# Shared on-chip state moved into a class, semaphore groups made named tuples, and the bf16 identity and causal masks produced on the chip from fp32 constants

A Trainium2 kernel in raw Bass, reviewed for correctness before it was run.

## The reference

~~~python
import numpy as np
import jax
import jax.numpy as jnp
def _softmax(x, axis=-1):
    return jax.nn.softmax(x, axis=axis)
def _gelu(x):
    return jax.nn.gelu(x, approximate=True)
def _silu(x):
    return jax.nn.silu(x)
def _sigmoid(x):
    return jax.nn.sigmoid(x)
def _layernorm(x, axis=-1, eps=1e-05):
    m = jnp.mean(x, axis=axis, keepdims=True)
    v = jnp.var(x, axis=axis, keepdims=True)
    return (x - m) / jnp.sqrt(v + eps)
def _scatter_add(tgt, idx, src, axis=0):
    return tgt.at[idx].add(src)
def _segment_sum(src, seg, n):
    return jax.ops.segment_sum(src, seg, n)
kernel_name = 'mk_seq_postln_d2_jaxref_r4_043220'
def setup_inputs(seed: int=0):
    np.random.seed(seed)
    _w = jnp.asarray
    def _L0_attn_setup():
        import jax, jax.numpy as jnp
        import numpy as np
        D_MODEL = 256
        LN_EPS = 1e-05
        DEN_EPS = 1e-06
        def _layer_norm(x, g, b):
            mu = jnp.mean(x, axis=-1, keepdims=True)
            var = jnp.mean(jnp.square(x - mu), axis=-1, keepdims=True)
            return (x - mu) * jax.lax.rsqrt(var + LN_EPS) * g + b
        key = jax.random.key(seed)
        ks = jax.random.split(key, 7)
        s = 1.0 / np.sqrt(D_MODEL)
        x = jax.random.normal(ks[0], (4, 512, D_MODEL), dtype=jnp.float32)
        qkv_w = jax.random.uniform(ks[1], (D_MODEL, 3 * D_MODEL), jnp.float32, -s, s)
        qkv_b = jax.random.uniform(ks[2], (3 * D_MODEL,), jnp.float32, -s, s)
        gate_w = jax.random.uniform(ks[3], (D_MODEL, D_MODEL), jnp.float32, -s, s)
        gate_b = jax.random.uniform(ks[4], (D_MODEL,), jnp.float32, -s, s)
        ln_g = jnp.ones((D_MODEL,), jnp.float32)
        ln_b = jnp.zeros((D_MODEL,), jnp.float32)
        return {'x': x, 'qkv_w': qkv_w, 'qkv_b': qkv_b, 'gate_w': gate_w, 'gate_b': gate_b, 'ln_g': ln_g, 'ln_b': ln_b}
    _L0_attn_in = _L0_attn_setup()
    def _L0_ffn_setup():
        import jax, jax.numpy as jnp
        import numpy as np
        B, N, DIM = (2, 512, 256)
        HEADS, DIM_HEAD, EXPERTS = (8, 64, 8)
        SCALE = DIM_HEAD ** (-0.5)
        key = jax.random.key(seed)
        ks = jax.random.split(key, 6)
        dim_inner = HEADS * DIM_HEAD
        return {'x': jax.random.normal(ks[0], (B, N, DIM), jnp.float32), 'w_q': jax.random.normal(ks[1], (DIM, dim_inner), jnp.float32) * 0.02, 'w_k': jax.random.normal(ks[2], (DIM, dim_inner), jnp.float32) * 0.02, 'w_gate': jax.random.normal(ks[3], (DIM, HEADS * EXPERTS), jnp.float32) * 0.02, 'value_experts': jax.random.normal(ks[4], (EXPERTS, HEADS, DIM, DIM_HEAD), jnp.float32) * 0.02, 'output_experts': jax.random.normal(ks[5], (EXPERTS, HEADS, DIM_HEAD, DIM), jnp.float32) * 0.02}
    _L0_ffn_in = _L0_ffn_setup()
    def _L1_attn_setup():
        import jax, jax.numpy as jnp
        import numpy as np
        NUM_HEADS = 16
        LN_EPS = 1e-05
        def _gelu(x):
            return jax.nn.gelu(x, approximate=False)
        key = jax.random.key(seed)
        ks = jax.random.split(key, 12)
        B, S, E = (2, 512, 256)
        H = E // 2
        s = lambda fan_in: 1.0 / np.sqrt(fan_in)
        inp = {'x': jax.random.normal(ks[0], (B, S, E), jnp.float32), 'Wq': jax.random.normal(ks[1], (E, E), jnp.float32) * s(E), 'bq': jnp.zeros((E,), jnp.float32), 'Wk': jax.random.normal(ks[2], (E, E), jnp.float32) * s(E), 'bk': jnp.zeros((E,), jnp.float32), 'Wv': jax.random.normal(ks[3], (E, E), jnp.float32) * s(E), 'bv': jnp.zeros((E,), jnp.float32), 'Wo': jax.random.normal(ks[4], (E, E), jnp.float32) * s(E), 'bo': jnp.zeros((E,), jnp.float32), 'dp_w1': jax.random.normal(ks[5], (E, H), jnp.float32) * s(E), 'dp_b1': jnp.zeros((H,), jnp.float32), 'ln_g': jnp.ones((H,), jnp.float32), 'ln_b': jnp.zeros((H,), jnp.float32), 'dp_w2': jax.random.normal(ks[6], (H, 1), jnp.float32) * s(H), 'dp_b2': jnp.zeros((1,), jnp.float32), 'g_w1': jax.random.normal(ks[7], (1, 16), jnp.float32), 'g_b1': jnp.zeros((16,), jnp.float32), 'g_w2': jax.random.normal(ks[8], (16, 1), jnp.float32) * s(16), 'g_b2': jnp.zeros((1,), jnp.float32)}
        return inp
    _L1_attn_in = _L1_attn_setup()
    def _L1_ffn_setup():
        import jax, jax.numpy as jnp
        import numpy as np
        D_IN, D_HID = (256, 1024)
        def _ternary(key, shape):
            return jax.random.randint(key, shape, -1, 2).astype(jnp.float32)
        def _tlin(x, w, s):
            return jnp.einsum('bsi,oi->bso', x, w) * s
        key = jax.random.key(seed)
        ks = jax.random.split(key, 12)
        inv = lambda fan: 1.0 / np.sqrt(fan).astype(np.float32)
        return {'x': jax.random.normal(ks[0], (4, 512, D_IN), dtype=jnp.float32), 'w1_w': _ternary(ks[1], (D_HID, D_IN)), 'w1_s': jax.random.uniform(ks[2], (D_HID,), dtype=jnp.float32) * inv(D_IN), 'w2_w': _ternary(ks[3], (D_HID, D_IN)), 'w2_s': jax.random.uniform(ks[4], (D_HID,), dtype=jnp.float32) * inv(D_IN), 'h1_w': _ternary(ks[5], (D_HID, D_HID)), 'h1_s': jax.random.uniform(ks[6], (D_HID,), dtype=jnp.float32) * inv(D_HID), 'h2_w': _ternary(ks[7], (D_HID, D_HID)), 'h2_s': jax.random.uniform(ks[8], (D_HID,), dtype=jnp.float32) * inv(D_HID), 'w3_w': _ternary(ks[9], (D_IN, D_HID)), 'w3_s': jax.random.uniform(ks[10], (D_IN,), dtype=jnp.float32) * inv(D_HID)}
    _L1_ffn_in = _L1_ffn_setup()
    _d = {'L0_attn_x': _L0_attn_in['x'], 'L0_attn_qkv_w': _L0_attn_in['qkv_w'], 'L0_attn_qkv_b': _L0_attn_in['qkv_b'], 'L0_attn_gate_w': _L0_attn_in['gate_w'], 'L0_attn_gate_b': _L0_attn_in['gate_b'], 'L0_attn_ln_g': _L0_attn_in['ln_g'], 'L0_attn_ln_b': _L0_attn_in['ln_b'], 'L0_ffn_w_q': _L0_ffn_in['w_q'], 'L0_ffn_w_k': _L0_ffn_in['w_k'], 'L0_ffn_w_gate': _L0_ffn_in['w_gate'], 'L0_ffn_value_experts': _L0_ffn_in['value_experts'], 'L0_ffn_output_experts': _L0_ffn_in['output_experts'], 'L1_attn_Wq': _L1_attn_in['Wq'], 'L1_attn_bq': _L1_attn_in['bq'], 'L1_attn_Wk': _L1_attn_in['Wk'], 'L1_attn_bk': _L1_attn_in['bk'], 'L1_attn_Wv': _L1_attn_in['Wv'], 'L1_attn_bv': _L1_attn_in['bv'], 'L1_attn_Wo': _L1_attn_in['Wo'], 'L1_attn_bo': _L1_attn_in['bo'], 'L1_attn_dp_w1': _L1_attn_in['dp_w1'], 'L1_attn_dp_b1': _L1_attn_in['dp_b1'], 'L1_attn_ln_g': _L1_attn_in['ln_g'], 'L1_attn_ln_b': _L1_attn_in['ln_b'], 'L1_attn_dp_w2': _L1_attn_in['dp_w2'], 'L1_attn_dp_b2': _L1_attn_in['dp_b2'], 'L1_attn_g_w1': _L1_attn_in['g_w1'], 'L1_attn_g_b1': _L1_attn_in['g_b1'], 'L1_attn_g_w2': _L1_attn_in['g_w2'], 'L1_attn_g_b2': _L1_attn_in['g_b2'], 'L1_ffn_w1_w': _L1_ffn_in['w1_w'], 'L1_ffn_w1_s': _L1_ffn_in['w1_s'], 'L1_ffn_w2_w': _L1_ffn_in['w2_w'], 'L1_ffn_w2_s': _L1_ffn_in['w2_s'], 'L1_ffn_h1_w': _L1_ffn_in['h1_w'], 'L1_ffn_h1_s': _L1_ffn_in['h1_s'], 'L1_ffn_h2_w': _L1_ffn_in['h2_w'], 'L1_ffn_h2_s': _L1_ffn_in['h2_s'], 'L1_ffn_w3_w': _L1_ffn_in['w3_w'], 'L1_ffn_w3_s': _L1_ffn_in['w3_s']}
    _x0 = _d['L0_attn_x']
    _d['L0_attn_x'] = jax.random.normal(jax.random.fold_in(jax.random.key(seed), 1), (4, 1024, 256), dtype=_x0.dtype)
    del _x0
    return _d
def reference(L0_attn_x, L0_attn_qkv_w, L0_attn_qkv_b, L0_attn_gate_w, L0_attn_gate_b, L0_attn_ln_g, L0_attn_ln_b, L0_ffn_w_q, L0_ffn_w_k, L0_ffn_w_gate, L0_ffn_value_experts, L0_ffn_output_experts, L1_attn_Wq, L1_attn_bq, L1_attn_Wk, L1_attn_bk, L1_attn_Wv, L1_attn_bv, L1_attn_Wo, L1_attn_bo, L1_attn_dp_w1, L1_attn_dp_b1, L1_attn_ln_g, L1_attn_ln_b, L1_attn_dp_w2, L1_attn_dp_b2, L1_attn_g_w1, L1_attn_g_b1, L1_attn_g_w2, L1_attn_g_b2, L1_ffn_w1_w, L1_ffn_w1_s, L1_ffn_w2_w, L1_ffn_w2_s, L1_ffn_h1_w, L1_ffn_h1_s, L1_ffn_h2_w, L1_ffn_h2_s, L1_ffn_w3_w, L1_ffn_w3_s):
    def _L0_attn_ref(x, qkv_w, qkv_b, gate_w, gate_b, ln_g, ln_b):
        import jax, jax.numpy as jnp
        import numpy as np
        D_MODEL = 256
        LN_EPS = 1e-05
        DEN_EPS = 1e-06
        def _layer_norm(x, g, b):
            mu = jnp.mean(x, axis=-1, keepdims=True)
            var = jnp.mean(jnp.square(x - mu), axis=-1, keepdims=True)
            return (x - mu) * jax.lax.rsqrt(var + LN_EPS) * g + b
        B, T, D = x.shape
        xn = _layer_norm(x, ln_g, ln_b)
        qkv = xn @ qkv_w + qkv_b
        q, k, v = jnp.split(qkv, 3, axis=-1)
        gate = jax.nn.sigmoid(xn @ gate_w + gate_b)
        k = k * gate
        q = jax.nn.elu(q) + 1.0
        k = jax.nn.elu(k) + 1.0
        attn = jnp.einsum('btd,bsd->bts', q, k)
        mask = jnp.tril(jnp.ones((T, T), dtype=attn.dtype))
        attn = attn * mask
        out_num = jnp.einsum('bts,bsd->btd', attn, v)
        k_cumsum = jnp.cumsum(k, axis=1)
        out_den = jnp.sum(q * k_cumsum, axis=-1, keepdims=True) + DEN_EPS
        return out_num / out_den
    def _L0_ffn_ref(x, w_q, w_k, w_gate, value_experts, output_experts):
        import jax, jax.numpy as jnp
        import numpy as np
        B, N, DIM = (2, 512, 256)
        HEADS, DIM_HEAD, EXPERTS = (8, 64, 8)
        SCALE = DIM_HEAD ** (-0.5)
        b, n, _ = x.shape
        q = (x @ w_q).reshape(b, n, HEADS, DIM_HEAD).transpose(0, 2, 1, 3)
        k = (x @ w_k).reshape(b, n, HEADS, DIM_HEAD).transpose(0, 2, 1, 3)
        gates = jax.nn.sigmoid((x @ w_gate).reshape(b, n, HEADS, EXPERTS).transpose(0, 2, 1, 3))
        sel = jnp.argmax(gates, axis=-1)
        gm = jax.nn.one_hot(sel, EXPERTS, dtype=x.dtype) * gates
        values = jnp.einsum('bhne,ehdk,bnd->bhnk', gm, value_experts, x)
        sim = jnp.einsum('bhid,bhjd->bhij', q * SCALE, k)
        causal_mask = jnp.triu(jnp.ones((n, n), dtype=bool), 1)
        sim = jnp.where(causal_mask, jnp.finfo(sim.dtype).min, sim)
        attn = jax.nn.softmax(sim, axis=-1)
        out = jnp.einsum('bhij,bhjk->bhik', attn, values)
        out = jnp.einsum('bhne,ehkd,bhnk->bhnd', gm, output_experts, out)
        return out.sum(axis=1)
    def _L1_attn_ref(x, Wq, bq, Wk, bk, Wv, bv, Wo, bo, dp_w1, dp_b1, ln_g, ln_b, dp_w2, dp_b2, g_w1, g_b1, g_w2, g_b2):
        import jax, jax.numpy as jnp
        import numpy as np
        NUM_HEADS = 16
        LN_EPS = 1e-05
        def _gelu(x):
            return jax.nn.gelu(x, approximate=False)
        B, S, E = x.shape
        Hn = NUM_HEADS
        Dh = E // Hn
        scale = Dh ** (-0.5)
        Q = (x @ Wq + bq).reshape(B, S, Hn, Dh)
        K = (x @ Wk + bk).reshape(B, S, Hn, Dh)
        V = (x @ Wv + bv).reshape(B, S, Hn, Dh)
        logits = jnp.einsum('bqhd,bkhd->bhqk', Q, K) * scale
        causal = jnp.tril(jnp.ones((S, S), bool))
        logits = jnp.where(causal, logits, -jnp.inf)
        attn = jax.nn.softmax(logits, axis=-1)
        h = x @ dp_w1 + dp_b1
        mu = h.mean(-1, keepdims=True)
        var = ((h - mu) ** 2).mean(-1, keepdims=True)
        h = (h - mu) / jnp.sqrt(var + LN_EPS) * ln_g + ln_b
        drift = (_gelu(h) @ dp_w2 + dp_b2)[..., 0]
        g = _gelu(drift[..., None] * g_w1[0] + g_b1)
        gate = jnp.tanh(g @ g_w2 + g_b2)[..., 0]
        gated = attn * gate[:, None, None, :]
        out = jnp.einsum('bhqk,bkhd->bqhd', gated, V).reshape(B, S, E)
        return out @ Wo + bo
    def _L1_ffn_ref(x, w1_w, w1_s, w2_w, w2_s, h1_w, h1_s, h2_w, h2_s, w3_w, w3_s):
        import jax, jax.numpy as jnp
        import numpy as np
        D_IN, D_HID = (256, 1024)
        def _ternary(key, shape):
            return jax.random.randint(key, shape, -1, 2).astype(jnp.float32)
        def _tlin(x, w, s):
            return jnp.einsum('bsi,oi->bso', x, w) * s
        h = jax.nn.silu(_tlin(x, w1_w, w1_s)) * _tlin(x, w2_w, w2_s)
        h = jax.nn.gelu(_tlin(h, h1_w, h1_s), approximate=False)
        h = jax.nn.gelu(_tlin(h, h2_w, h2_s), approximate=False)
        return _tlin(h, w3_w, w3_s)
    x = L0_attn_x
    x = _layernorm(x + _L0_attn_ref(x, L0_attn_qkv_w, L0_attn_qkv_b, L0_attn_gate_w, L0_attn_gate_b, L0_attn_ln_g, L0_attn_ln_b), axis=-1)
    x = _layernorm(x + _L0_ffn_ref(x, L0_ffn_w_q, L0_ffn_w_k, L0_ffn_w_gate, L0_ffn_value_experts, L0_ffn_output_experts), axis=-1)
    x = _layernorm(x + _L1_attn_ref(x, L1_attn_Wq, L1_attn_bq, L1_attn_Wk, L1_attn_bk, L1_attn_Wv, L1_attn_bv, L1_attn_Wo, L1_attn_bo, L1_attn_dp_w1, L1_attn_dp_b1, L1_attn_ln_g, L1_attn_ln_b, L1_attn_dp_w2, L1_attn_dp_b2, L1_attn_g_w1, L1_attn_g_b1, L1_attn_g_w2, L1_attn_g_b2), axis=-1)
    x = _layernorm(x + _L1_ffn_ref(x, L1_ffn_w1_w, L1_ffn_w1_s, L1_ffn_w2_w, L1_ffn_w2_s, L1_ffn_h1_w, L1_ffn_h1_s, L1_ffn_h2_w, L1_ffn_h2_s, L1_ffn_w3_w, L1_ffn_w3_s), axis=-1)
    return x
_drawn_inputs = setup_inputs
def setup_inputs(seed=0):
    import zlib
    import numpy as np
    out = dict(_drawn_inputs(seed))
    spreads = {'L0_attn_ln_g': (1.0, 0.6),
     'L0_attn_ln_b': (0.0, 0.1),
     'L1_attn_bq': (0.0, 0.8),
     'L1_attn_bk': (0.0, 2.0),
     'L1_attn_bv': (0.0, 0.8),
     'L1_attn_bo': (0.0, 0.1),
     'L1_attn_dp_b1': (0.0, 0.8),
     'L1_attn_ln_g': (1.0, 0.6),
     'L1_attn_ln_b': (0.0, 0.8),
     'L1_attn_g_b1': (0.0, 0.411)}
    factors = {'L0_attn_gate_w': 8.0,
     'L0_attn_gate_b': 21.663,
     'L0_ffn_w_q': 8.0,
     'L0_ffn_w_k': 8.0,
     'L0_ffn_w_gate': 8.0,
     'L0_ffn_value_experts': 8.0,
     'L0_ffn_output_experts': 8.0,
     'L1_attn_Wq': 4.0,
     'L1_attn_Wk': 3.945,
     'L1_attn_Wv': 2.674,
     'L1_attn_g_w1': 4.078,
     'L1_ffn_w1_w': 8.0,
     'L1_ffn_w1_s': 8.0,
     'L1_ffn_w2_w': 8.0,
     'L1_ffn_w2_s': 8.0,
     'L1_ffn_h1_w': 8.0,
     'L1_ffn_h1_s': 8.0,
     'L1_ffn_h2_w': 8.0,
     'L1_ffn_h2_s': 8.0,
     'L1_ffn_w3_w': 8.0,
     'L1_ffn_w3_s': 8.0}
    for name, (base, spread) in spreads.items():
        noise = np.random.default_rng([zlib.crc32(name.encode()), seed]).standard_normal(out[name].shape)
        drawn = base * np.exp(spread * noise) if base else spread * noise
        out[name] = jnp.asarray(drawn.astype(out[name].dtype))
    for name, factor in factors.items():
        out[name] = (out[name] * factor).astype(out[name].dtype)
    return out
~~~

## The kernel before

This version passed the check below.

Parts that the change does not touch are left out, as marked.

~~~python
from contextlib import ExitStack
from types import SimpleNamespace
import numpy as np
import concourse.bass as bass
from concourse import mybir
ALU = mybir.AluOpType
ACT = mybir.ActivationFunctionType
F32 = mybir.dt.float32
F32R = mybir.dt.float32r
BF16 = mybir.dt.bfloat16
AX_X = mybir.AxisListType.X
P = 128
D = 256
KC = D // P
SEQS = 4
T = 1024
NT = T // P
HALF = 512
NH = T // HALF
EPS = 1e-5
DEN_EPS = 1e-6
H0, DH0, NE = 8, 64, 8
SCALE0 = DH0 ** -0.5
H1, DH1 = 16, 16
SCALE1 = DH1 ** -0.5
G1 = 4
HID = 1024
HC = HID // P
def bank(ps, n, lo=0, hi=HALF, rows=slice(0, P)):
    return ps[rows, n * HALF + lo:n * HALF + hi]
def halves(lo, hi):
    return [(max(lo, h * HALF), min(hi, (h + 1) * HALF)) for h in range(NH) if max(lo, h * HALF) < min(hi, (h + 1) * HALF)]
class Chain:
    def __init__(self, engine, sem):
        self.engine, self.sem, self.n = engine, sem, 0
    def __call__(self, instruction):
        self.n += 1
        instruction.then_inc(self.sem, 1)
        self.engine.wait_ge(self.sem, self.n)
def signals(nc, ctx, stage, names):
    return SimpleNamespace(**{n: ctx.enter_context(nc.semaphore(f"{stage}_{n}")) for n in names.split()})
def clear(pool, stale):
    for sem in vars(stale).values():
        pool.sem_clear(sem)
NORM = "src_in stats moments sd chain x_norm transposed xT_ready out_done"
def give_y(nc, own, m):
    m.ys += 1
    m.y = own.enter_context(nc.sbuf_tensor(f"sb_y{m.ys}", [P, NT, D], F32))
def inverse_sd(step, dve, m, r, var, sd):
    step(dve.reciprocal(r[:, :], sd[:, :]))
    step(dve.tensor_tensor(sd[:, :], r[:, :], r[:, :], ALU.mult))
    step(dve.scalar_tensor_tensor(sd[:, :], var, m.eps[:, 0:1], sd[:, :], ALU.add, ALU.mult))
    step(dve.tensor_scalar(sd[:, :], sd[:, :], -0.5, 1.5, ALU.mult, ALU.add))
    step(dve.tensor_tensor(r[:, :], r[:, :], sd[:, :], ALU.mult))
def norm_stage(nc, m, s, stale, src, dst=None, affine=None):
    with ExitStack() as own, nc.Block() as block:
        if not affine:
            give_y(nc, own, m)
        raw = m.x if affine else m.y
        xn = m.y2 if affine else m.x
        @block.sync
        def _(sp):
            for h in range(2):
                sp.dma_start(raw[:, 4 * h:4 * h + 4, :], src[:, 4 * h:4 * h + 4, :]).then_inc(s.src_in, 16)
            if dst is not None:
                for h in range(2):
                    sp.wait_ge(s.x_norm, 4 * h + 4)
                    sp.dma_start(dst[:, 4 * h:4 * h + 4, :], xn[:, 4 * h:4 * h + 4, :]).then_inc(s.out_done, 16)
                sp.wait_ge(s.out_done, 32)
        @block.vector
        def _(dve):
            dve.wait_ge(s.src_in, 32)
            for t in range(NT):
                dve.bn_stats(m.stats[:, t, :], raw[:, t, :]).then_inc(s.stats, 1)
            dve.wait_ge(s.stats, NT)
            for t in range(NT):
                dve.bn_aggr(m.moments[:, t, :], m.stats[:, t, :]).then_inc(s.moments, 1)
            dve.wait_ge(s.sd, 1)
            inverse_sd(Chain(dve, s.chain), dve, m, m.rstd, m.moments[:, :, 1], m.sd)
            for t in range(NT):
                dve.tensor_scalar(xn[:, t, :], raw[:, t, :], m.moments[:, t, 0:1], m.rstd[:, t:t + 1],
                                  ALU.subtract, ALU.mult).then_inc(s.x_norm, 1)
        @block.scalar
        def _(act):
            act.wait_ge(s.moments, NT)
            act.activation(m.sd[:, :], m.moments[:, :, 1], ACT.Sqrt, bias=m.eps[:, 0:1]).then_inc(s.sd, 1)
            if dst is None:
                for t in range(NT):
                    act.wait_ge(s.transposed, t + 1)
                    for c in range(KC):
                        out, got = m.xT[:, c, t * P:(t + 1) * P], bank(m.ps, t % 2, c * P, (c + 1) * P)
                        if affine:
                            act.activation(out, got, ACT.Identity, scale=affine[0][:, c:c + 1],
                                           bias=affine[1][:, c:c + 1]).then_inc(s.xT_ready, 1)
                        else:
                            act.copy(out, got).then_inc(s.xT_ready, 1)
        @block.gpsimd
        def _(pool):
            clear(pool, stale)
        @block.tensor
        def _(pe):
            if dst is None:
                for t in range(NT):
                    pe.wait_ge(s.x_norm, t + 1)
                    if t >= 2:
                        pe.wait_ge(s.xT_ready, KC * (t - 1))
                    for c in range(KC):
                        last = pe.transpose(bank(m.ps, t % 2, c * P, (c + 1) * P), xn[:, t, c * P:(c + 1) * P], m.ident[:, :])
                    last.then_inc(s.transposed, 1)
PROJ1 = "gate_mm qk_mm v_mm gate_read half_gate k_gated min_ready relu_ready exp_ready v_read qkT_ready chain"
ATTN1 = "score_mm score_copied masked out_mm den y_ready y_out rden"
def layer1(nc, ctx, m, I, src, dst):
    sb = lambda name, shape, dt=F32: ctx.enter_context(nc.sbuf_tensor("l1_" + name, shape, dt))
# ... lines 114 to 121 left out
    AT = sb("AT", [P, NT, T])
    den = sb("den", [P, NT, 2])
    ld = signals(nc, ctx, "l1_load", "weights ones hb")
    s0 = signals(nc, ctx, "l1_norm", NORM)
    s1 = signals(nc, ctx, "l1_proj", PROJ1)
    s2 = signals(nc, ctx, "l1_attn", ATTN1)
    with nc.Block() as block:
        @block.sync
        def _(sp):
            pairs = [(wqkv, "wqkv"), (wgate, "wgate"), (bqkv, "bqkv"), (bgate, "bgate"), (bv, "bv"), (lng, "lng"), (lnb, "lnb")]
            for tile, name in pairs:
                sp.dma_start(tile[:], I[name]).then_inc(ld.weights, 16)
            sp.wait_ge(ld.weights, 16 * len(pairs))
        @block.vector
        def _(dve):
            dve.memset(v[:, :, D:D + 2], 1.0).then_inc(ld.ones, 1)
            dve.wait_ge(ld.weights, 16 * 7)
            dve.tensor_scalar(hbgate[:, :], bgate[:, :], 0.5, None, ALU.mult).then_inc(ld.hb, 1)
    NG = KC * NH
    with nc.Fori(0, SEQS) as b:
        norm_stage(nc, m, s0, s2, src[b], affine=(lng, lnb))
        with nc.Block() as block:
# ... lines 144 to 154 left out
            def _(pe):
                def product(out, w, lo, n):
                    for c in range(KC):
                        last = pe.matmul(out, w[:, c, lo:lo + P], m.xT[:, c, n * HALF:(n + 1) * HALF],
                                         start=(c == 0), stop=(c == KC - 1))
                    return last
                for g in range(NG):
                    n, c = divmod(g, KC)
# ... lines 163 to 169 left out
                for t in range(NT):
                    if t >= 2:
                        pe.wait_ge(s.v_read, t - 1)
                    for c in range(KC):
                        last = pe.matmul(bank(m.ps, t % 2, 0, D), m.xT[:, c, t * P:(t + 1) * P],
                                         wqkv[:, c, 2 * D:3 * D], start=(c == 0), stop=(c == KC - 1))
                    last.then_inc(s.v_mm, 1)
# ... lines 177 to 187 left out
            def _(dve):
                for g in range(NG):
# ... lines 190 to 197 left out
                    dve.wait_ge(s.k_gated, g + 1)
                    dve.tensor_scalar(neg[:, 2 * g, :], kg[:, g, :], 0.0, None, ALU.min).then_inc(s.min_ready, 1)
                    dve.tensor_scalar(kT[:, c, cols], kg[:, g, :], 0.0, None, ALU.max).then_inc(s.relu_ready, 1)
                    dve.wait_ge(s.qk_mm, 2 * g + 2)
                    q = bank(m.ps, 6 + g % 2)
# ... lines 203 to 207 left out
        with ExitStack() as own, nc.Block() as block:
# ... lines 209 to 244 left out
            def _(dve):
                for t in range(NT):
                    dve.wait_ge(s.out_mm, t + 1)
                    dve.tensor_scalar(den[:, t, 0:1], bank(m.ps, 4 + t % 2, D, D + 1), DEN_EPS, None, ALU.add).then_inc(s.den, 1)
                    dve.wait_ge(s.den, t + 1)
                    dve.reciprocal(den[:, t, 1:2], den[:, t, 0:1]).then_inc(s.rden, 1)
# ... lines 251 to 265 left out
CLAMP = 80.0
def layer2(nc, ctx, m, I, src, dst):
    sb = lambda name, shape, dt=F32: ctx.enter_context(nc.sbuf_tensor("l2_" + name, shape, dt))
# ... lines 269 to 277 left out
    ones = lambda h: slice(DH0 * (1 - h % 2), DH0 * (1 - h % 2) + DH0)
    ld = signals(nc, ctx, "l2_load", "weights ones")
    s0 = signals(nc, ctx, "l2_norm", NORM)
    s1 = signals(nc, ctx, "l2_gates", GATES2)
    s2 = signals(nc, ctx, "l2_attn", ATTN2)
    s3 = signals(nc, ctx, "l2_out", OUT2)
    with nc.Block() as block:
        @block.sync
        def _(sp):
            pairs = [(wq, "wq2"), (wk, "wk2"), (wg, "wg2"), (ve, "ve2"), (prio, "prio"), (klo, "klo"), (pick, "pick")]
            for tile, name in pairs:
                sp.dma_start(tile[:], I[name]).then_inc(ld.weights, 16)
            sp.wait_ge(ld.weights, 16 * len(pairs))
        @block.vector
        def _(dve):
            dve.memset(vx[:, :, :, :], 1.0).then_inc(ld.ones, 1)
    def gates_and_values(own):
        sb = lambda name, shape, dt=F32: own.enter_context(nc.sbuf_tensor("l2a_" + name, shape, dt))
        N = NT * H0 * NE
# ... lines 297 to 299 left out
        VM = 4
        vm = sb("vm", [P, VM, NE * DH0])
        RING = 6
        by_head = lambda x: x[:, :].rearrange("p (n e) -> p n e", e=NE)
        s = s1
        with nc.Block() as block:
# ... lines 306 to 309 left out
            def _(pe):
                for t in range(NT):
                    for c in range(KC):
                        last = pe.matmul(bank(m.ps, 7, t * 64, t * 64 + 64), m.xT[:, c, t * P:(t + 1) * P], wg[:, c, :],
                                         start=(c == 0), stop=(c == KC - 1))
                last.then_inc(s.logits, 1)
                for t in range(NT):
                    for h in range(H0):
# ... lines 318 to 320 left out
                        for c in range(KC):
                            last = pe.matmul(bank(m.ps, n % RING), m.xT[:, c, t * P:(t + 1) * P], ve[:, c, h, :],
                                             start=(c == 0), stop=(c == KC - 1))
                        last.then_inc(s.value_mm, 1)
                    if t == 1:
                        pe.wait_ge(s.hilo, 2)
                        for t2 in range(NT):
                            at = t2 * P
                            last = pe.transpose(bank(m.ps, 6, at, at + P), hilo[:, t2, :, :].rearrange("p a b -> p (a b)"),
                                                m.ident[:, :])
                            if t2 % 4 == 3:
                                last.then_inc(s.gmT_mm, 1)
# ... lines 333 to 340 left out
            def _(dve):
# ... lines 342 to 345 left out
                dve.wait_ge(s.exp_out, 1)
                step(dve.tensor_scalar(g[:, :], e[:, :], 1.0, None, ALU.add))
                step(dve.reciprocal(g[:, :], g[:, :]))
                step(dve.tensor_reduce(top[:, :], by_head(g), AX_X, ALU.max))
# ... lines 350 to 374 left out
    def attention(own):
        sb = lambda name, shape, dt=F32: own.enter_context(nc.sbuf_tensor("l2b_" + name, shape, dt))
        RK = 3
# ... lines 378 to 384 left out
        with nc.Block() as block:
            @block.tensor
            def _(pe):
                def project(h, w, n, mm):
                    for c in range(KC):
                        last = pe.matmul(bank(m.ps, 6 + n), w[:, c, h * P:(h + 1) * P], m.xT[:, c, n * HALF:(n + 1) * HALF],
                                         start=(c == 0), stop=(c == KC - 1))
                    last.then_inc(mm, 1)
                def maxima(h, t):
# ... lines 394 to 398 left out
                    for lo, hi_ in halves(0, (t + 1) * P):
                        last = pe.matmul(bank(m.ps, 2, lo, hi_), qst[:, h % RK, t * P:(t + 1) * P], kst[:, h % RK, lo:hi_],
                                         start=True, stop=True)
                    last = pe.matmul(bank(m.ps, 2, t * P, (t + 1) * P), m.ident16[:, :], m.mask_qk[:, :],
                                     start=False, stop=True, skip_group_check=True)
                    last.then_inc(s.max_mm, 1)
                def scores(h, k):
# ... lines 406 to 409 left out
                    for lo, hi_ in halves(k * P, T):
# ... lines 411 to 413 left out
                        if lo == k * P:
                            pe.matmul(bank(m.ps, 0, lo, lo + P), m.ident16[:, :], m.mask_kq[:, :], start=False, stop=False)
                        last = pe.matmul(out, m.negones[:, :], shift[:, h % 2, lo:hi_], start=False, stop=True)
                    last.then_inc(s.score_mm, 1)
                def weighted(h, k):
# ... lines 419 to 497 left out
            def _(pool):
                clear(pool, s1)
                for h in range(H0):
# ... lines 501 to 503 left out
                    pool.tensor_tensor(shift[:, h % 2, :].rearrange("p (t q) -> p t q", t=NT),
                                       m.ident[:, :].unsqueeze(1).to_broadcast([P, NT, P]),
                                       mx[:, h, :].unsqueeze(2).to_broadcast([P, NT, P]), ALU.mult).then_inc(s.shift_ready, 1)
    def output_experts(own, b):
        sb = lambda name, shape, dt=F32: own.enter_context(nc.sbuf_tensor("l2c_" + name, shape, dt))
        sel = sb("sel", [P, H0 // 2 * NE, P], F32R)
        oe = sb("oe", [P, 2, NE, D])
        RT = 4
        routed = sb("routed", [P, RT, HALF])
        AHEAD = 2
# ... lines 514 to 575 left out
def layer3(nc, ctx, m, I, src, dst):
    sb = lambda name, shape, dt=F32: ctx.enter_context(nc.sbuf_tensor("l3_" + name, shape, dt))
    GROUPS = H1 // G1
    R = 4 * DH1
    HPC = P // R
    QC = H1 // HPC
    HF = 128
    GF = 16
# ... lines 584 to 592 left out
    vx = sb("vx", [P, NT, H1, 2 * DH1])
    ld = signals(nc, ctx, "l3_load", "weights ones")
    s0 = signals(nc, ctx, "l3_norm", NORM)
    s1 = signals(nc, ctx, "l3_proj", PROJ3)
    s2 = signals(nc, ctx, "l3_attn", ATTN3)
    s3 = signals(nc, ctx, "l3_out", OUT3)
    with nc.Block() as block:
        @block.sync
        def _(sp):
            pairs = [(wq, "wq3"), (wk, "wk3"), (wv, "wv3"), (wo, "wo3"), (bq, "bq3"), (bk, "bk3"), (bv, "bv3"), (bo, "bo3"),
                     (w1, "w13"), (hv, "hv3"), (gv, "gv3"), (b2, "b23"), (qneg, "qneg3"), (kneg, "kneg3"), (den_of, "den_of")]
            for tile, name in pairs:
                sp.dma_start(tile[:], I[name]).then_inc(ld.weights, 16)
            sp.wait_ge(ld.weights, 16 * len(pairs))
        @block.vector
        def _(dve):
            dve.memset(vx[:, :, :, :], 1.0).then_inc(ld.ones, 1)
    def projections(own):
        sb = lambda name, shape, dt=F32: own.enter_context(nc.sbuf_tensor("l3a_" + name, shape, dt))
        RZ = 4
# ... lines 613 to 615 left out
        g = sb("g", [P, NT, GF])
        st, mom, sd, r = sb("st", [P, NT, 6]), sb("mom", [P, NT, 2]), sb("sd", [P, NT]), sb("r", [P, NT])
        drift, gate = sb("drift", [P, NT]), sb("gate", [P, NT])
        items = [(c, n, kind) for c in range(QC) for n in range(NH) for kind in "qk"]
        s = s1
        with nc.Block() as block:
            @block.tensor
            def _(pe):
                for t in range(NT):
                    for c in range(KC):
                        last = pe.matmul(bank(m.ps, 4, t * HF, (t + 1) * HF), m.xT[:, c, t * P:(t + 1) * P], w1[:, c, :],
                                         start=(c == 0), stop=(c == KC - 1))
                    last.then_inc(s.h_mm, 1)
                for t in range(NT):
                    if t >= 2:
                        pe.wait_ge(s.v_read, t - 1)
                    for c in range(KC):
                        last = pe.matmul(bank(m.ps, 6 + t % 2, 0, D), m.xT[:, c, t * P:(t + 1) * P], wv[:, c, :],
                                         start=(c == 0), stop=(c == KC - 1))
                    last.then_inc(s.v_mm, 1)
                for i, (q, n, kind) in enumerate(items):
# ... lines 637 to 639 left out
                    for c in range(KC):
                        last = pe.matmul(bank(m.ps, i % 4), w[:, c, q * P:(q + 1) * P], m.xT[:, c, n * HALF:(n + 1) * HALF],
                                         start=(c == 0), stop=(c == KC - 1))
                    last.then_inc(s.qk_mm, 1)
            @block.scalar
            def _(act):
                act.wait_ge(s.var_ready, NT)
                act.activation(sd[:, :], mom[:, :, 1], ACT.Sqrt, bias=m.eps[:, 0:1]).then_inc(s.sd_ready, 1)
                act.wait_ge(s.hn_ready, 1)
                act.activation(h[:, :, :], h[:, :, :], ACT.Gelu).then_inc(s.gelu_ready, 1)
# ... lines 650 to 668 left out
            def _(dve):
# ... lines 670 to 680 left out
                dve.wait_ge(s.sd_ready, 1)
                inverse_sd(step, dve, m, r, mom[:, :, 1], sd)
                step(dve.tensor_tensor(h[:, :, :], h[:, :, :], over_f(mom[:, :, 0], HF), ALU.subtract))
                step(dve.tensor_tensor(h[:, :, :], h[:, :, :], over_f(r[:, :], HF), ALU.mult))
# ... lines 685 to 691 left out
                step(dve.tensor_reduce(drift[:, :], h[:, :, :], AX_X, ALU.add))
                step(dve.tensor_scalar(drift[:, :], drift[:, :], b2[:, 0:1], None, ALU.add))
                step(dve.tensor_tensor(g[:, :, :], over_f(drift[:, :], GF), over_t(gv[:, 0, :], GF), ALU.mult))
                dve.tensor_tensor(g[:, :, :], g[:, :, :], over_t(gv[:, 1, :], GF), ALU.add).then_inc(s.g_ready, 1)
# ... lines 696 to 700 left out
                for t in range(NT):
                    dve.tensor_scalar(vx[:, t, :, 0:DH1], v[:, t, :].rearrange("p (h k) -> p h k", h=H1), gate[:, t:t + 1],
                                      None, ALU.mult).then_inc(s.vx_ready, 1)
                for i, (q, n, kind) in enumerate(items):
                    dve.wait_ge(s.z_hi, i + 1)
# ... lines 706 to 708 left out
    def attention(own, oraw):
        sb = lambda name, shape, dt=F32: own.enter_context(nc.sbuf_tensor("l3b_" + name, shape, dt))
# ... lines 711 to 714 left out
        def rows(h):
            return slice(R * (h % HPC), R * (h % HPC) + R)
        order = [(g, k, i) for g in range(GROUPS) for k in range(NT) for i in range(G1)]
        with nc.Block() as block:
            @block.tensor
            def _(pe):
                def maxima(g, k, i, n):
# ... lines 722 to 724 left out
                    for lo, hi in halves(0, (k + 1) * P):
                        pe.matmul(bank(m.ps, 6, lo, hi), qst[rr, h // HPC, k * P:(k + 1) * P], kst[rr, h // HPC, lo:hi],
                                  start=True, stop=True)
                    pe.matmul(bank(m.ps, 6, k * P, (k + 1) * P), m.ident16[:, :], m.mask_qk[:, :], start=False, stop=True,
                              skip_group_check=True).then_inc(s.max_mm, 1)
                def scores(g, k, i, n):
# ... lines 731 to 735 left out
                    for lo, hi in halves(k * P, T):
                        out = bank(m.ps, 2 + 2 * (n % 2), lo, hi)
                        pe.matmul(out, kst[rr, h // HPC, k * P:(k + 1) * P], qst[rr, h // HPC, lo:hi], start=True, stop=False)
                        if lo == k * P:
                            pe.matmul(bank(m.ps, 2 + 2 * (n % 2), lo, lo + P), m.ident16[:, :], m.mask_kq[:, :],
                                      start=False, stop=False)
                        last = pe.matmul(out, m.negones[:, :], shift[:, g % 2, i, lo:hi], start=False, stop=True)
                    last.then_inc(s.score_mm, 1)
                def weighted(g, k):
# ... lines 745 to 784 left out
            def _(pool):
                clear(pool, s1)
                for n, (g, k, i) in enumerate(order):
                    pool.wait_ge(s.max_read, n + 1)
                    if g >= 2 and k == 0 and i == 0:
                        pool.wait_ge(s.score_mm, G1 * NT * (g - 1))
                    pool.tensor_scalar(shift[:, g % 2, i, k * P:(k + 1) * P], m.ident[:, :], mx[:, G1 * g + i, k:k + 1],
                                       None, ALU.mult).then_inc(s.shift_ready, 1)
    def output(own, oraw, b):
        sb = lambda name, shape, dt=F32: own.enter_context(nc.sbuf_tensor("l3c_" + name, shape, dt))
# ... lines 795 to 835 left out
    with nc.Fori(0, SEQS) as b:
# ... lines 837 to 839 left out
        with ExitStack() as own:
            oraw = own.enter_context(nc.sbuf_tensor("l3_oraw", [P, GROUPS, T], F32))
# ... lines 842 to 847 left out
def layer4(nc, ctx, m, I, src, dst):
    sb = lambda name, shape, dt=F32: ctx.enter_context(nc.sbuf_tensor("l4_" + name, shape, dt))
# ... lines 850 to 852 left out
    s3v = sb("s3", [P, D])
    ld = signals(nc, ctx, "l4_load", "weights")
    s0 = signals(nc, ctx, "l4_norm", NORM)
    s1 = signals(nc, ctx, "l4_ffn", FFN4)
    with nc.Block() as block:
        @block.sync
        def _(sp):
            pairs = [(w1, "w14"), (w2, "w24"), (h1, "h14"), (h2, "h24"), (w3, "w34"), (scale, "scale4"), (s3v, "s34")]
            for tile, name in pairs:
                sp.dma_start(tile[:], I[name]).then_inc(ld.weights, 16)
            sp.wait_ge(ld.weights, 16 * len(pairs))
    def net(own, b):
        sb = lambda name, shape, dt=F32: own.enter_context(nc.sbuf_tensor("l4a_" + name, shape, dt))
        sil = sb("sil", [P, 4, HALF])
        u = sb("u", [P, 3, HC, HALF])
        ys = sb("ys", [P, 2, D])
        per_n = 4 * HC
        s = s1
        def at(n, stage, o):
            return per_n * n + (2 * o if stage == 0 else 2 * HC + (stage - 1) * HC + o)
        def made(n, stage, o=0):
            return 3 * HC * n + HC * stage + o
        with nc.Block() as block:
            @block.tensor
            def _(pe):
                def product(i, w, kc, o, x):
                    if i >= 6:
                        j = i - 6
                        nn, r = divmod(j, per_n)
                        pe.wait_ge(s.h_ready, made(nn, 0, r // 2 + 1) if r < 2 * HC else made(nn, 1, r - 2 * HC + 1))
                    for c in range(kc):
                        last = pe.matmul(bank(m.ps, i % 6), w[:, c, o * P:(o + 1) * P], x(c), start=(c == 0), stop=(c == kc - 1))
                    last.then_inc(s.mm, 1)
                for n in range(NH):
                    for o in range(HC):
                        x = lambda c: m.xT[:, c, n * HALF:(n + 1) * HALF]
                        product(at(n, 0, o), w1, KC, o, x)
                        product(at(n, 0, o) + 1, w2, KC, o, x)
                    for stage, w in ((1, h1), (2, h2)):
                        pe.wait_ge(s.h_ready, made(n, stage))
                        for o in range(HC):
                            product(at(n, stage, o), w, HC, o, lambda c: u[:, stage - 1, c, :])
                    pe.wait_ge(s.h_ready, made(n, 3))
                    for j in range(HALF // P):
                        t = n * (HALF // P) + j
                        if t >= 2:
                            pe.wait_ge(s.scaled, t - 1)
                        for c in range(HC):
                            last = pe.matmul(bank(m.ps, 6 + t % 2, 0, D), u[:, 2, c, j * P:(j + 1) * P], w3[:, c, :],
                                             start=(c == 0), stop=(c == HC - 1))
                        last.then_inc(s.out_mm, 1)
            @block.scalar
            def _(act):
                for n in range(NH):
                    for o in range(HC):
                        i = at(n, 0, o)
                        act.wait_ge(s.mm, i + 1)
                        k = HC * n + o
                        if k >= 4:
                            act.wait_ge(s.h_ready, made((k - 4) // HC, 0, (k - 4) % HC + 1))
                        act.activation(sil[:, k % 4, :], bank(m.ps, i % 6), ACT.Silu, scale=scale[:, 0, o:o + 1]).then_inc(s.silu_ready, 1)
                    act.wait_ge(s.h_ready, made(n, 1))
                    for stage in (1, 2):
                        for o in range(HC):
                            i = at(n, stage, o)
                            act.wait_ge(s.mm, i + 1)
                            if stage == 2 and n and o == 0:
                                act.wait_ge(s.out_mm, HALF // P * n)
                            act.activation(u[:, stage, o, :], bank(m.ps, i % 6), ACT.Gelu,
                                           scale=scale[:, 1 + stage, o:o + 1]).then_inc(s.h_ready, 1)
            @block.vector
            def _(dve):
                for n in range(NH):
                    for o in range(HC):
                        i, k = at(n, 0, o) + 1, HC * n + o
                        dve.wait_ge(s.mm, i + 1)
                        dve.wait_ge(s.silu_ready, k + 1)
                        if n and o == 0:
                            dve.wait_ge(s.mm, at(n - 1, 1, HC))
                            dve.wait_ge(s.h_ready, made(n, 0))
                        dve.scalar_tensor_tensor(u[:, 0, o, :], bank(m.ps, i % 6), scale[:, 1, o:o + 1], sil[:, k % 4, :],
                                                 ALU.mult, ALU.mult).then_inc(s.h_ready, 1)
                    for j in range(HALF // P):
                        t = n * (HALF // P) + j
                        dve.wait_ge(s.out_mm, t + 1)
                        if t >= 2:
                            dve.wait_ge(s.y_ready, t - 1)
                        dve.tensor_tensor(ys[:, t % 2, :], bank(m.ps, 6 + t % 2, 0, D), s3v[:, :], ALU.mult).then_inc(s.scaled, 1)
                        dve.wait_ge(s.scaled, t + 1)
                        dve.tensor_tensor(m.y[:, t, :], ys[:, t % 2, :], m.x[:, t, :], ALU.add).then_inc(s.y_ready, 1)
            @block.gpsimd
            def _(pool):
                clear(pool, s0)
            @block.sync
            def _(sp):
                store_y(sp, m, s, dst[b])
    with nc.Fori(0, SEQS) as b:
        norm_stage(nc, m, s0, s1, src[b])
        with ExitStack() as own:
            give_y(nc, own, m)
            net(own, b)
def program(nc, I, layers, src, scratch, out):
    with ExitStack() as ctx:
        sb = lambda name, shape, dt=F32: ctx.enter_context(nc.sbuf_tensor("sb_" + name, shape, dt))
        m = SimpleNamespace(
            ys=0,
            ps=ctx.enter_context(nc.psum_tensor("sums", [P, 8 * HALF], F32)),
            x=sb("x", [P, NT, D]), xT=sb("xT", [P, KC, T]),
            stats=sb("stats", [P, NT, 6]), moments=sb("moments", [P, NT, 2]), sd=sb("sd", [P, NT]), rstd=sb("rstd", [P, NT]),
            eps=sb("eps", [P, 1]), ident=sb("ident", [P, P]), ident16=sb("ident16", [P, P], BF16),
            mask_kq=sb("mask_kq", [P, P], BF16), mask_qk=sb("mask_qk", [P, P], BF16),
            negones=sb("negones", [P, P], F32R),
        )
        ld = signals(nc, ctx, "load", "consts made")
        with nc.Block() as block:
            @block.sync
            def _(sp):
                for name in ("ident", "ident16", "mask_kq", "mask_qk"):
                    sp.dma_start(vars(m)[name][:, :], I[name]).then_inc(ld.consts, 16)
                sp.wait_ge(ld.consts, 64)
            @block.vector
            def _(dve):
                dve.memset(m.eps[:, :], EPS).then_inc(ld.made, 1)
                dve.memset(m.x[:, 0, 0:P], -1.0).then_inc(ld.made, 1)
                dve.wait_ge(ld.made, 2)
                dve.tensor_copy(m.negones[:, :], m.x[:, 0, 0:P]).then_inc(ld.made, 1)
        rows = lambda dram: dram.rearrange("(b t p) d -> b p t d", b=SEQS, p=P)
        here = src
        for n, layer in enumerate(layers):
            with ExitStack() as own:
                if layer is layer1:
                    m.y2 = own.enter_context(nc.sbuf_tensor("sb_affine_in", [P, NT, D], F32))
                layer(nc, own, m, I, rows(here), rows(scratch[n]))
            here = scratch[n]
        with ExitStack() as own:
            sa, sbb = signals(nc, own, "last_a", NORM), signals(nc, own, "last_b", "nothing")
            with nc.Fori(0, SEQS) as b:
                norm_stage(nc, m, sa, sbb, rows(here)[b], dst=rows(out)[b])
                with nc.Block() as block:
                    @block.gpsimd
                    def _(pool):
                        clear(pool, sa)
def lay(w):
    return w.reshape(w.shape[0] // P, P, -1).transpose(1, 0, 2)
def by_partition(v):
    return v.reshape(-1, P).T
def to_all(v):
    return np.broadcast_to(v.reshape(1, -1), (P, v.size))
def constants():
    import ml_dtypes
    bf = ml_dtypes.bfloat16
    k, q = np.meshgrid(np.arange(P), np.arange(P), indexing="ij")
    return {
        "ident": np.eye(P, dtype=np.float32), "ident16": np.eye(P, dtype=bf),
        "mask_kq": np.where(q < k, -1e30, 0.0).astype(bf), "mask_qk": np.where(k < q, -1e30, 0.0).astype(bf),
    }
def layout1(i):
    return {
        "wqkv": lay(i["L0_attn_qkv_w"]), "wgate": lay(i["L0_attn_gate_w"]), "bqkv": by_partition(i["L0_attn_qkv_b"]),
        "bgate": by_partition(i["L0_attn_gate_b"]), "bv": to_all(i["L0_attn_qkv_b"][2 * D:]),
        "lng": by_partition(i["L0_attn_ln_g"]), "lnb": by_partition(i["L0_attn_ln_b"]),
    }
def layout2(i):
    twice = lambda w: lay(np.broadcast_to(w.reshape(D, H0, 1, DH0), (D, H0, 2, DH0)).reshape(D, -1))
    pick = np.zeros((P, H0 // 2, NE, 2), np.float32)
    for c in range(H0 // 2):
        for e in range(NE):
            for a in range(2):
                pick[(2 * c + a) * NE + e::H0 * NE, c, e, a] = 1.0
    ve = i["L0_ffn_value_experts"].transpose(2, 1, 0, 3)
    oe = i["L0_ffn_output_experts"].reshape(NE, H0 // 2, P, D).transpose(2, 1, 0, 3)
    return {
        "wq2": twice(i["L0_ffn_w_q"]), "wk2": twice(i["L0_ffn_w_k"]), "wg2": lay(i["L0_ffn_w_gate"]),
        "ve2": lay(ve.reshape(D, -1)).reshape(P, KC, H0, NE * DH0), "oe2": oe,
        "prio": to_all(np.arange(NE, 0, -1, dtype=np.float32)),
        "klo": np.where(np.arange(P) < P // 2, 0.0, -1.0).astype(np.float32).reshape(P, 1), "pick": pick.reshape(P, -1),
    }
def layout3(i):
    fold = lambda w: w.reshape(-1, H1, 1, DH1)
    stack = lambda w: np.broadcast_to(fold(w), (fold(w).shape[0], H1, 4, DH1)).reshape(-1, 4 * D)
    part = np.arange(P) % (4 * DH1) // DH1
    wo = np.zeros((H1, 2 * DH1, D), np.float32)
    wo[:, :DH1] = i["L1_attn_Wo"].reshape(H1, DH1, D)
    r, c = np.meshgrid(np.arange(P), np.arange(P), indexing="ij")
    return {
        "wq3": lay(stack(i["L1_attn_Wq"])), "wk3": lay(stack(i["L1_attn_Wk"])), "wv3": lay(i["L1_attn_Wv"]),
        "wo3": lay(wo.reshape(-1, D)), "bq3": by_partition(stack(i["L1_attn_bq"])), "bk3": by_partition(stack(i["L1_attn_bk"])),
        "bv3": to_all(i["L1_attn_bv"]), "bo3": to_all(i["L1_attn_bo"]), "w13": lay(i["L1_attn_dp_w1"]),
        "hv3": np.stack([to_all(i["L1_attn_" + n]) for n in ("dp_b1", "ln_g", "ln_b", "dp_w2")], 1),
        "gv3": np.stack([to_all(i["L1_attn_" + n]) for n in ("g_w1", "g_b1", "g_w2")], 1),
        "b23": np.concatenate([to_all(i["L1_attn_dp_b2"]), to_all(i["L1_attn_g_b2"])], 1),
        "qneg3": np.where(part >= 2, -1.0, 0.0).astype(np.float32).reshape(P, 1),
        "kneg3": np.where(part % 2 == 1, -1.0, 0.0).astype(np.float32).reshape(P, 1),
        "den_of": ((r // 32 == c // 32) & (r % 32 == DH1 + c % DH1)).astype(np.float32),
    }
def layout4(i):
    n = lambda name: i["L1_ffn_" + name]
    return {
        "w14": lay(n("w1_w").T), "w24": lay(n("w2_w").T), "h14": lay(n("h1_w").T), "h24": lay(n("h2_w").T),
        "w34": lay(n("w3_w").T), "scale4": np.stack([by_partition(n(x)) for x in ("w1_s", "w2_s", "h1_s", "h2_s")], 1),
        "s34": to_all(n("w3_s")),
    }
def kernel(**inputs):
    import concourse.bacc as bacc
    from concourse.bass_utils import run_bass_kernel_spmd
    given = {name: np.asarray(a) for name, a in inputs.items()}
    arrays = {"tokens": given["L0_attn_x"].reshape(SEQS * T, D), **constants(), **layout1(given), **layout2(given),
              **layout3(given), **layout4(given)}
    arrays = {name: np.ascontiguousarray(a) for name, a in arrays.items()}
    nc = bacc.Bacc("TRN2", target_bir_lowering=False, num_devices=1)
    I = {name: nc.dram_tensor(name, a.shape, mybir.dt.from_np(a.dtype), kind="ExternalInput").ap() for name, a in arrays.items()}
    scratch = [nc.dram_tensor(f"sums{n}", (SEQS * T, D), F32, kind="Internal").ap() for n in range(1, 5)]
    out = nc.dram_tensor("normed", (SEQS * T, D), F32, kind="ExternalOutput").ap()
    program(nc, I, [layer1, layer2, layer3, layer4], I["tokens"], scratch, out)
    got = run_bass_kernel_spmd(nc, [arrays], core_ids=[0]).results[0]["normed"]
    return got.reshape(SEQS, T, D)
~~~

## The change

The shared tiles that every layer uses become attributes of a `Memory` class, and each group of semaphores becomes a named tuple that `clear` can iterate directly. The host no longer needs `ml_dtypes`. It sends the identity and both causal masks as fp32, and the Vector engine casts them once, at start-up, into the bf16 tiles that the matmuls read. The masking constant becomes a power of two, -2^100, so the cast to bf16 is exact.

~~~diff
--- before.py
+++ after.py
@@ -1,6 +1,6 @@
+from collections import namedtuple
 from contextlib import ExitStack
-from types import SimpleNamespace
 import numpy as np
 import concourse.bass as bass
 from concourse import mybir
 ALU = mybir.AluOpType
@@ -25,8 +25,20 @@
 SCALE1 = DH1 ** -0.5
 G1 = 4
 HID = 1024
 HC = HID // P
+class Memory:
+    def __init__(self, nc, ctx):
+        def sb(name, shape, dt=F32):
+            return ctx.enter_context(nc.sbuf_tensor("sb_" + name, shape, dt))
+        self.ps = ctx.enter_context(nc.psum_tensor("sums", [P, 8 * HALF], F32))
+        self.x, self.xT = sb("x", [P, NT, D]), sb("xT", [P, KC, T])
+        self.y, self.ys, self.y2 = None, 0, None
+        self.stats, self.moments = sb("stats", [P, NT, 6]), sb("moments", [P, NT, 2])
+        self.sd, self.rstd, self.eps = sb("sd", [P, NT]), sb("rstd", [P, NT]), sb("eps", [P, 1])
+        self.ident, self.ident16 = sb("ident", [P, P]), sb("ident16", [P, P], BF16)
+        self.mask_kq, self.mask_qk = sb("mask_kq", [P, P], BF16), sb("mask_qk", [P, P], BF16)
+        self.negones = sb("negones", [P, P], F32R)
 def bank(ps, n, lo=0, hi=HALF, rows=slice(0, P)):
     return ps[rows, n * HALF + lo:n * HALF + hi]
 def halves(lo, hi):
     return [(max(lo, h * HALF), min(hi, (h + 1) * HALF)) for h in range(NH) if max(lo, h * HALF) < min(hi, (h + 1) * HALF)]
@@ -37,11 +49,11 @@
         self.n += 1
         instruction.then_inc(self.sem, 1)
         self.engine.wait_ge(self.sem, self.n)
 def signals(nc, ctx, stage, names):
-    return SimpleNamespace(**{n: ctx.enter_context(nc.semaphore(f"{stage}_{n}")) for n in names.split()})
+    return namedtuple(stage, names)(*(ctx.enter_context(nc.semaphore(f"{stage}_{n}")) for n in names.split()))
 def clear(pool, stale):
-    for sem in vars(stale).values():
+    for sem in stale:
         pool.sem_clear(sem)
 NORM = "src_in stats moments sd chain x_norm transposed xT_ready out_done"
 def give_y(nc, own, m):
     m.ys += 1
@@ -953,30 +965,27 @@
             net(own, b)
 def program(nc, I, layers, src, scratch, out):
     with ExitStack() as ctx:
         sb = lambda name, shape, dt=F32: ctx.enter_context(nc.sbuf_tensor("sb_" + name, shape, dt))
-        m = SimpleNamespace(
-            ys=0,
-            ps=ctx.enter_context(nc.psum_tensor("sums", [P, 8 * HALF], F32)),
-            x=sb("x", [P, NT, D]), xT=sb("xT", [P, KC, T]),
-            stats=sb("stats", [P, NT, 6]), moments=sb("moments", [P, NT, 2]), sd=sb("sd", [P, NT]), rstd=sb("rstd", [P, NT]),
-            eps=sb("eps", [P, 1]), ident=sb("ident", [P, P]), ident16=sb("ident16", [P, P], BF16),
-            mask_kq=sb("mask_kq", [P, P], BF16), mask_qk=sb("mask_qk", [P, P], BF16),
-            negones=sb("negones", [P, P], F32R),
-        )
+        m = Memory(nc, ctx)
+        mask_kq, mask_qk = sb("mask_kq32", [P, P]), sb("mask_qk32", [P, P])
         ld = signals(nc, ctx, "load", "consts made")
         with nc.Block() as block:
             @block.sync
             def _(sp):
-                for name in ("ident", "ident16", "mask_kq", "mask_qk"):
-                    sp.dma_start(vars(m)[name][:, :], I[name]).then_inc(ld.consts, 16)
-                sp.wait_ge(ld.consts, 64)
+                for tile, name in ((m.ident, "ident"), (mask_kq, "mask_kq"), (mask_qk, "mask_qk")):
+                    sp.dma_start(tile[:, :], I[name]).then_inc(ld.consts, 16)
+                sp.wait_ge(ld.consts, 48)
             @block.vector
             def _(dve):
                 dve.memset(m.eps[:, :], EPS).then_inc(ld.made, 1)
                 dve.memset(m.x[:, 0, 0:P], -1.0).then_inc(ld.made, 1)
                 dve.wait_ge(ld.made, 2)
                 dve.tensor_copy(m.negones[:, :], m.x[:, 0, 0:P]).then_inc(ld.made, 1)
+                dve.wait_ge(ld.consts, 48)
+                dve.tensor_copy(m.ident16[:, :], m.ident[:, :]).then_inc(ld.made, 1)
+                dve.tensor_copy(m.mask_kq[:, :], mask_kq[:, :]).then_inc(ld.made, 1)
+                dve.tensor_copy(m.mask_qk[:, :], mask_qk[:, :]).then_inc(ld.made, 1)
         rows = lambda dram: dram.rearrange("(b t p) d -> b p t d", b=SEQS, p=P)
         here = src
         for n, layer in enumerate(layers):
             with ExitStack() as own:
@@ -998,14 +1007,13 @@
     return v.reshape(-1, P).T
 def to_all(v):
     return np.broadcast_to(v.reshape(1, -1), (P, v.size))
 def constants():
-    import ml_dtypes
-    bf = ml_dtypes.bfloat16
     k, q = np.meshgrid(np.arange(P), np.arange(P), indexing="ij")
+    hidden = np.float32(-2.0 ** 100)
     return {
-        "ident": np.eye(P, dtype=np.float32), "ident16": np.eye(P, dtype=bf),
-        "mask_kq": np.where(q < k, -1e30, 0.0).astype(bf), "mask_qk": np.where(k < q, -1e30, 0.0).astype(bf),
+        "ident": np.eye(P, dtype=np.float32), "mask_kq": np.where(q < k, hidden, np.float32(0.0)),
+        "mask_qk": np.where(k < q, hidden, np.float32(0.0)),
     }
 def layout1(i):
     return {
         "wqkv": lay(i["L0_attn_qkv_w"]), "wgate": lay(i["L0_attn_gate_w"]), "bqkv": by_partition(i["L0_attn_qkv_b"]),
~~~

## The check

The check is the build for the chip, then a run in the instruction-level simulator with its race detector on. The run must end, and the outputs must be finite and agree with the reference within bounds. The ways it can end:

A. it passes
B. a data race: two accesses to the same memory (SBUF, PSUM or DRAM) that nothing orders, a PSUM bank conflict among them
C. a semaphore race: a wait that different increments can meet, or an increment or clear that is not ordered with a wait and can change what the wait sees
D. deadlock or hang: instructions wait on each other for ever, whether the build finds the cycle, the simulator stops, or the run times out
E. NaN or inf turns up in an output or on the way
F. wrong values: finite, but they differ from the reference by more than the check allows
G. a read of memory that was never written or still holds another tile's data, or an access out of bounds
H. the build refuses the kernel: no space, an operand or instruction that the hardware rules do not allow, or a check of the builder such as low-precision accumulation
I. the chip stops the program with an error

## The review, before the run

**Start-up block: loads and casts.** SP issues three DMAs, each with `.then_inc(ld.consts, 16)`, so the total is 48. SP and the Vector engine both wait for 48, the full sum, so no partial completion can satisfy either wait. No wait for the old total of 64 remains.

The three casts follow `dve.wait_ge(ld.consts, 48)` in the Vector stream. Their sources `m.ident`, `mask_kq` and `mask_qk` have therefore landed, and their destinations are three separate tiles with no earlier writer.

**`ld.made`.** The two memsets bring it to 2, and `dve.wait_ge(ld.made, 2)` orders the read of `m.x` behind its memset. The other four increments come later on the same engine and end at 6. Nothing waits for 3 to 6.

The old version already left the `negones` copy without a wait and relied on the end of the `Block` before TensorE read it. The `v` and `vx` memsets in the layers do the same. The new casts use that same ordering. SP still waits for its own DMAs inside the block.

**Names and dtypes.** `I["mask_kq"]` and `I["mask_qk"]` are now fp32 arrays loaded into fp32 tiles, so the HWDGE queue does no casting. `ident16` has left `constants()`, and no shown line asks for `I["ident16"]`. The matmul operands `m.ident16`, `m.mask_kq` and `m.mask_qk` are still bf16, so every matmul keeps its dtypes.

**Numerics.** `-2.0 ** 100` parses as -(2^100), about -1.27e30. It is exact in bf16 and fp32, and 0 and 1 are exact too. In the identity product, each zero times -2^100 is a zero, so no NaN arises. A masked score becomes about -1.27e30, and subtracting the row maximum does not move it. Scaling by 0.125 or 0.25 leaves it finite, and exp gives 0, as with -1e30. For the maxima, every row keeps its diagonal element, so a real score wins.

The mask orientation (`q < k` for `mask_kq`, `k < q` for `mask_qk`) is unchanged.

**Named tuples.** `namedtuple(stage, names)` splits on blanks and keeps the order, so each semaphore meets its own field. Stage names such as `l1_load` and `last_b` are valid identifiers. The visible lists hold no duplicates, keywords or leading underscores. The names in the lists out of view that are read as attributes cannot be keywords. `clear` iterates over the semaphores themselves, in the same order as before. The semaphore count is unchanged.

**`Memory`.** It allocates PSUM and then the same SBUF tiles in the same order and shapes. `ys` starts at 0. `y` and `y2` are ordinary attributes that `give_y` and `program` set before use. The old `vars(m)[name]` lookup is gone. `SimpleNamespace` is no longer imported, and both visible uses are gone.

**Space.** This is the place that deserves the least trust. `mask_kq32` and `mask_qk32` are entered on the outer `ctx`, so 2 × 512 B = 1 KiB per partition stays allocated through every layer. The shared tiles were about 18.1 KiB and become 19.1 KiB.

In layer 4, the weights are 8 + 8 + 32 + 32 + 8 KiB plus about 1.1 KiB. `sil`, `u`, `ys` and `y` add 8 + 48 + 2 + 8 KiB. The total is about 174 KiB with the masks included. The Trainium skill's page "SBUF — State Buffer" puts usable space near 208 KiB per partition.

In layers 2 and 3, some ring sizes are out of view. The visible pieces suggest 170 to 190 KiB, though wide rings in layer 3 could come closer. The narrow scoping of `y`, `oe` and `oraw` shows that space was watched. An overflow needs a previous margin under 1 KiB, which nothing visible shows. The added KiB leaves the alignment of later tiles as it was.

Everything else, including the PSUM banks, loop counts and `sem_clear` placement, is untouched code that passed.

Chances: A 88%, B 2%, C 1%, D 1%, E 1%, F 1%, G 1%, H 5%, I 0%.
Forecast: A.

## The result

The version passed the check.

## Which parts matter

Each of these was run through the same check:

- the change without its part at lines 979 to 1007 (from `rows = lambda dram: dram.rearrange("(b t p) d -> b p t d", b=SEQS, p=P`) of the kernel before: was refused by the build ("ValueError: only gpsimd can initiate dmas that cast (dtypes that differ, or float32r to float32r), but attempted to cast in_=AP(tensor=DRamTensorHandle(name='mask_kq', shape=VecI64([128, 128]), dtype=dt.bfloat16, base_partition=0, manual_sbuf_range=None, manual_base_name=None, donated_from=None), offset=0, ap=[[128, 128], [1, 128]], const_val=None, runtime_checks=(), dep_tracking_offset=None) to out=AP(tensor=SBTensorHandle(name='sb_mask_kq32', shape=VecI64([128, 128]), dtype=dt.float32, base_partition=0, manual_sbuf_range=None, manual_base_name=None, do")

## Why

**Host arrays and start-up loads.** This is the coupling that the part-left-out run tests. In the new block SP issues `sp.dma_start(tile[:, :], I[name])` into `mask_kq, mask_qk = sb("mask_kq32", [P, P]), sb("mask_qk32", [P, P])`, which default to `F32`. The arrays must then be fp32 too, and `np.where(q < k, hidden, np.float32(0.0))` makes them so.

With the old `constants()` kept, the arrays were bf16. The build refused: "only gpsimd can initiate dmas that cast", with `name='mask_kq'` as `dt.bfloat16` and `sb_mask_kq32` as `dt.float32`. The host dtype and the tile dtype had to move together. The cast to bf16 is done by `dve.tensor_copy`, not by a DMA.

**Order of the casts.** Three loads each add 16 to `ld.consts`, so its final value is 48. The Vector engine passes `dve.wait_ge(ld.consts, 48)` before it reads `m.ident` or either fp32 mask, so all three loads have landed.
- A wait for 32 could pass with one or more loads incomplete. Not run.
- A wait left at 64 would never be met. Not run.

**Order of the later reads.** Nothing waits on `ld.made` above 2, so the casts are not signalled to TensorE by a semaphore. What separates them from the matmuls is the end of the `Block`. The `m.negones` copy relied on that in the version before, which passed the same check. The passing run with the race detector on covers the three new copies.

**Mask numbers.** `hidden` is -2^100, about -1.27e30. This power of two survives the cast to bf16 exactly, and it is far above any score in size. The mask reaches PSUM through `m.ident16`, where each output sums one product by 1 and 127 products by 0. A finite mask makes those 127 zeros. A mask of -inf would have made 0 × -inf, which is NaN. Not run.

**Semaphore groups.** `signals` now returns a named tuple, and `clear` became `for sem in stale:`. The two edits need each other: `vars()` fails on a named tuple, and a `SimpleNamespace` cannot be iterated. Names, order and count of semaphores are as before, so every clear reaches the same set.

**`Memory`.** Its constructor allocates the same tiles in the same order as the old keyword list. `y` and `y2` start as `None`. `give_y` sets `y`, and `program` sets `y2` for layer 1 alone, whose `norm_stage` call passes `affine`. The calls in layers 2 and 3 are left out of the print.

**Space.** The two fp32 masks are entered on the outer `ctx`, so 1 KiB per partition stays in use through all layers. The build accepted it.

**Not settled.** The margin in SBUF is unknown, since several layer 2 and layer 3 tile sizes are left out. No run separates the class and the named tuple from the rest of the change. The part left out starts at line 979, where the four new Vector lines go in, so that run seems to leave out the casts as well as the new `constants()`; its message names the DMA alone.

## On a chip

No run on a chip is shown. The exp code of layers 2 and 3 is left out, as is the use of `CLAMP`. If masked scores near -1.27e30 reach exp unclamped, they probably lie outside the range that the table cuts into buckets, and the Trainium skill's "ScalarE activation tables: per-element evaluation and per-set limits" sends inputs outside that range to a saturation cubic. No page states its value for exp at such an input, and the old -1e30 masks posed the same question.

## The review in hindsight

The forecast was right. The deciding step was to follow each constant from host array to tile to engine: "`I["mask_kq"]` and `I["mask_qk"]` are now fp32 arrays loaded into fp32 tiles, so the HWDGE queue does no casting." The part-left-out run shows that the build depends on this pairing.

The count of `ld.consts` (3 × 16 = 48, two waits, no 64 left) closed the hang and the early read. The remark that `negones` already relied on the end of the `Block` closed the missing wait on `ld.made`.

The choice of space as the least trusted place was fair. The review computed layer 4 at about 174 KiB and said that sizes in layers 2 and 3 were out of view. The build then accepted the kernel.

One small gap remains. The review checks `signals` and `clear` separately and does not say that either edit alone would break the program.

## What to carry to other kernels

When a constant's dtype changes, follow it from the host array through the DMA to the tile. A mismatch on a sync-queue DMA is a cast, and the build refused exactly that here. When loads are removed from a shared semaphore, recount the sum and every wait on it, since no count short of the full sum, 16 for each load, shows that all the data has landed.
